# A change to a kernel

A Trainium2 kernel in raw Bass. Each change is traced through the code before it is run; then its result is given, and at the end why.

## The inputs

From the reference program:

~~~python
kernel_name = 'mk_seq_preln_d1_jaxref_r8_18ed53'
~~~

The reference program's inputs, by name, type and shape:

~~~text
L0_attn_x: float32 [4, 512, 128]
L0_attn_W_kqv: float32 [128, 384]
L0_attn_m: float32 [16, 1, 1]
L0_ffn_Wqkv: float32 [6, 128, 3072]
L0_ffn_q_scale: float32 [6, 64]
L0_ffn_k_scale: float32 [6, 64]
L0_ffn_Wo: float32 [6, 1024, 128]
L0_ffn_ln_g: float32 [6, 128]
L0_ffn_ln_b: float32 [6, 128]
L0_ffn_W1: float32 [6, 128, 682]
L0_ffn_b1: float32 [6, 682]
L0_ffn_W2: float32 [6, 341, 128]
L0_ffn_b2: float32 [6, 128]
~~~

## The kernel

This version passes the check below. Parts that the changes do not touch are left out, as marked.

~~~python
from contextlib import ExitStack
import numpy as np
import concourse.bass as bass
from concourse import mybir
F32 = mybir.dt.float32
F32R = mybir.dt.float32r
BF16 = mybir.dt.bfloat16
ALU = mybir.AluOpType
ACT = mybir.ActivationFunctionType
AX_X = mybir.AxisListType.X
P = 128
SEQS, TOK, D = 4, 512, 128
CHUNKS = TOK // P
HEADS = 16
GLOBAL_DIM = D // HEADS
GROUP = 4
SLOT = P // GROUP
MAX_ROW = 3 * GLOBAL_DIM + 4
GROUPS = SEQS * GROUP
STEPS = 2 * CHUNKS
DEPTH = 6
DIM_HEAD = 64
INNER = HEADS * DIM_HEAD
PAIRS = INNER // P
WINDOW = 32
# ... lines 26 to 30 left out
GPB = HEADS // GROUP
HALF_HEAD = DIM_HEAD // 2
FFN = int(D * 4 * 2 / 3)
FFN_TILES = [(j * P, min(P, FFN - j * P)) for j in range(-(-FFN // P))]
NF = len(FFN_TILES)
BODIES = DEPTH * SEQS
LN_EPS = 1e-5
MASKED = -1e30
NORM_SHIFT = 20
# ... lines 40 to 43 left out
def rotary_constants():
# ... lines 45 to 51 left out
    scale = base[None, :] ** power[:, None]
    scale = np.concatenate([scale, scale], -1).astype(np.float32)
# ... lines 54 to 57 left out
def shape_constants():
# ... lines 59 to 64 left out
    first = near.copy()
# ... lines 66 to 68 left out
    masks = np.concatenate([by_rows(np.eye(HALF_P)), by_rows(first), by_rows(near), np.eye(P)], 1).astype(np.float32)
# ... lines 70 to 93 left out
LOW_Q, LOW_K, SIGN_Q, SIGN_K, M_HI_Q, M_LO_Q, M_HI_K, M_LO_K, C_EPS, C_TINY, C_SHIFT, C_ZERO = range(12)
def build_program(nc, x, w_kqv, m, w_qkv, q_scale, k_scale, w_o, ln_g, ln_b, w_1, b_1, w_2, b_2,
                  rotary, masks, blocks, wide, out):
    with ExitStack() as ctx:
        def sb(name, shape, dt=F32):
            return ctx.enter_context(nc.sbuf_tensor(name, shape, dt))
        def sem(name):
            return ctx.enter_context(nc.semaphore(name))
        ring = [ctx.enter_context(nc.psum_tensor(f"ring{i}", [P, 2, 512], F32)) for i in range(4)]
        bank = [ring[i // 2][:, i % 2, :] for i in range(8)]
# ... lines 104 to 113 left out
        eye, mean_w, head_ones = (wide_sb[:, i * P:(i + 1) * P] for i in range(3))
        q_pos = wide_sb[:, 3 * P:3 * P + TOK]
        k_pos = wide_sb[:, 3 * P + TOK:3 * P + 2 * TOK]
        def const(i, rows=P):
            return wide_sb[0:rows, 3 * P + 2 * TOK + i:3 * P + 2 * TOK + i + 1]
        zero = const(C_ZERO)
# ... lines 120 to 125 stand in the diff
        x_tok = sb("x_tok", [P, SEQS * CHUNKS, D])
        state = sb("state", [P, SEQS * TOK])
        w_hi = sb("w_hi", [P, 3 * INNER], F32R)
        w_lo = sb("w_lo", [P, 3 * INNER], F32R)
        wqk_hi, wqk_lo = (w[:, 0:2 * INNER].rearrange("p (t g x n) -> p t g x n", t=2, g=GPB, x=2) for w in (w_hi, w_lo))
        wv_hi, wv_lo = (w[:, 2 * INNER:3 * INNER] for w in (w_hi, w_lo))
        w_raw = sb("w_raw", [P, 2, 3, P])
        wo_sb = sb("wo_sb", [P, 2 * GPB, D])
        w1_raw = sb("w1_raw", [P, 2 * FFN])
        w1_hi = sb("w1_hi", [P, 2 * FFN], F32R)
        w1_lo = sb("w1_lo", [P, 2 * FFN], F32R)
        w2_sb = sb("w2_sb", [P, NF, D])
        parts_sb = sb("parts_sb", [P, 4, TOK], F32R)
        xs_hi, xs_lo, y_hi, y_lo = (parts_sb[:, i, :] for i in range(4))
# ... lines 140 to 143 left out
        by_cos = sb("by_cos", [P, 2, 2, TOK])
        by_sin = sb("by_sin", [P, 2, 2, TOK])
        rotated = by_cos
# ... lines 147 to 152 left out
        o_feat = sb("o_feat", [P, 2 * GPB, TOK])
# ... lines 154 to 156 left out
        sq_f = sb("sq_f", [P, TOK])
        rstd_f = q_pos
        y_f = sq_f
        gates = sb("gates", [P, NF, TOK])
        mask_raw = by_cos[:].rearrange("p a b t -> p (a b t)")[:, 0:2 * HALF_P + 4 * NEAR + P]
# ... lines 162 to 168 left out
        add_k = by_cos[:].rearrange("p a b t -> p (a b) t")
# ... lines 170 to 185 left out
        ka = [w1_hi[:, 0:TOK], w1_lo[:, 0:TOK], ka_more[:, 0, :], ka_more[:, 1, :]]
# ... lines 187 to 197 left out
        v0 = sem("dve_setup")
# ... lines 199 to 227 left out
        a_x1 = sem("g_x_residual")
        a_yt = sem("g_y_turned")
        a_state = sem("g_state_ready")
        s_xs = sem("xs_ready")
        s_xhi = sem("xs_hi_written")
# ... lines 233 to 238 stand in the diff
        s_ln = [sem("q_ln"), sem("k_ln")]
        s_r = [sem("q_rnorm"), sem("k_rnorm")]
        s_fin = [sem("q_final"), sem("k_final")]
        s_v = sem("v_proj")
        s_ve = sem("v_out")
# ... lines 244 to 260 left out
        f_mean = sem("f_mean")
        f_cen = sem("f_cen")
        f_sq = sem("f_sq")
        f_var = sem("f_var")
        f_ln = sem("f_ln")
# ... lines 266 to 269 left out
        f_h = sem("f_h")
        f_he = sem("f_he")
# ... lines 272 to 277 left out
        O_BANK, TURN_BANK = bank[6], bank[7]
# ... lines 279 to 300 left out
        TURNS = turn_order()
        NORMS = [x for x in TURNS if x[0] in "xy"]
# ... lines 303 to 306 left out
        def _(sp):
# ... lines 308 to 317 left out
            sp.dma_start(rot_sb[:], rotary).then_inc(s_par, 16)
# ... lines 319 to 333 left out
            def load_w2(l):
# ... lines 335 to 338 left out
                sp.dma_start(w2_sb[0:FFN_TILES[-1][1], NF - 1, :], w_2[l, (NF - 1) * P:FFN, :]).then_inc(s_w2, 16)
            def body(g, l_rest=None, l_next=None):
                for p in range(PAIRS):
                    if l_next is not None:
                        if p == 0:
                            sp.wait_ge(s_w, PAIRS * l_next - 1)
                            load_pair(l_next, 0)
                        if p + 1 < PAIRS:
                            sp.wait_ge(s_w, PAIRS * l_next + p)
                            load_pair(l_next, p + 1)
                    if l_rest is not None:
                        if p == 0:
                            load_w1(l_rest)
                        if p == 2:
                            load_wo(l_rest)
                        if p == PAIRS - 1:
                            load_w2(l_rest)
# ... lines 356 to 359 left out
            with nc.allow_non_contiguous_dma("per-feature parameters, once"):
# ... lines 361 to 368 left out
                for k, off in enumerate((FFN, 0)):
                    for j, (at, n) in enumerate(FFN_TILES):
                        sp.dma_start(b1_sb[0:n, k * NF + j, :], b_1[:, off + at:off + at + n].rearrange("l d -> d l")
# ... lines 372 to 375 left out
            def layer(l, first=False, last=False):
                body(SEQS * l, l_rest=None if first else l)
                with sp.Fori(1, SEQS - 1) as s:
                    body(SEQS * l + s)
                body(SEQS * l + SEQS - 1, l_next=None if last else l + 1)
            layer(0, first=True)
            with sp.Fori(1, DEPTH - 1) as l:
                layer(l)
            layer(DEPTH - 1, last=True)
# ... lines 385 to 390 left out
        PARAM_LOADS = 1 + 4 * GROUP + 3 + 2 * NF
        CONST_LOADS = 4 + 4
        @block.gpsimd
        def _(pool):
            pool.memset(m_col[:], 0.0).then_inc(s_zero, 1)
            def split_pair(l, pair):
# ... lines 397 to 405 left out
                for half in range(2):
                    pool.tensor_tensor(hi_half[:, :, half, :, :], raw_half[:, :, half, :, :],
                                       zero.unsqueeze(2).unsqueeze(3).to_broadcast([P, 2, 2, HALF_HEAD]), ALU.add)
                pool.tensor_tensor(wv_hi[:, own], raw[:, V_W, :], zero.to_broadcast([P, P]), ALU.add).then_inc(p_hi, 1)
# ... lines 410 to 415 left out
            def sum_squares(n, i):
                pool.wait_ge(s_sq[i], n + 1)
                if not (isinstance(n, int) and n == 0):
                    pool.wait_ge(s_n2[i], n)
# ... lines 420 to 426 stand in the diff
                pool.wait_ge(f_x, ready)
                pool.tensor_tensor(scratch[0:HALF, 1:2], zero[0:HALF, :], zero[0:HALF, :], ALU.add)
                at = (g % SEQS) * TOK
                src = (state[0:HALF, bass.ds(at, TOK)], state[HALF:P, bass.ds(at, TOK - 1)])
# ... lines 431 to 433 left out
                pool.tensor_tensor(scratch[0:HALF, 1:2], zero[0:HALF, :], zero[0:HALF, :], ALU.add)
# ... lines 435 to 438 left out
            def shift_tokens(f):
                pool.wait_ge(f_mid, f + 1)
                if not (isinstance(f, int) and f == 0):
                    pool.wait_ge(f_cen, f)
                pool.tensor_tensor(scratch[0:HALF, 1:2], zero[0:HALF, :], zero[0:HALF, :], ALU.add)
                at = (f % SEQS) * TOK
                pool.tensor_copy(x_sh[0:HALF, :], state[0:HALF, bass.ds(at, TOK)])
                pool.tensor_copy(x_sh[HALF:P, 1:TOK], state[HALF:P, bass.ds(at, TOK - 1)]).then_inc(f_sh, 1)
                pool.wait_ge(f_sh, f + 1)
            def split_w1(l):
                pool.wait_ge(s_w1, 16 * (l + 1))
                if isinstance(l, int) and l == 0:
                    pool.wait_ge(f_x, 1)
                else:
                    pool.wait_ge(f_h, 2 * NF * SEQS * l)
                pool.tensor_tensor(w1_hi[:], w1_raw[:], zero.to_broadcast([P, 2 * FFN]), ALU.add).then_inc(p_w1, 1)
                pool.wait_ge(p_w1, l + 1)
                pool.tensor_tensor(w1_lo[:], w1_raw[:], w1_hi[:].bitcast(F32), ALU.subtract).then_inc(s_w1s, 1)
            def body(g, age=2, l_next=None, last=False):
                for grp in range(GPB):
                    n = GPB * g + grp
                    if grp == 1 and age > 0:
                        shift_tokens(g - 1)
                    if not (last and grp == GPB - 1):
                        for i in range(2):
                            sum_squares(n + 1, i)
                        for i in range(2):
                            rotate(n + 1, i)
                        if grp in (0, 2):
                            pool.wait_ge(s_rot[1], n + 2)
                    if grp == 2 and not last:
                        pool.wait_ge(s_p[1], GPB * (g + 1))
                        pool.wait_ge(s_v, V_HALF * (2 * g + 2))
                        shifted_input(g + 1, 1 if age < 2 else g - 1)
                    if l_next is not None:
                        pool.wait_ge(s_p[1], n + 1)
                        pool.wait_ge(s_v, V_HALF * (2 * g + (1 if grp < GPB // 2 else 2)))
                        for pair in (2 * grp, 2 * grp + 1):
                            split_pair(l_next, pair)
                        if grp == 0:
                            pool.wait_ge(s_w, PAIRS * l_next + 2)
            pool.wait_ge(s_const, 16 * CONST_LOADS)
            def split_group(g, k):
                j = 2 * g + k
                pool.wait_ge(a_hi, j + 1)
                pool.tensor_tensor(part_hi[:], part_hi[:], (add_q, add_k)[k][:, g % GROUP, :], ALU.add).then_inc(a_mix, 1)
# ... lines 485 to 497 left out
            def layer(l, first=False, last=False):
                body(SEQS * l, age=0 if first else 2)
                body(SEQS * l + 1, age=1 if first else 2)
                split_w1(l)
                body(SEQS * l + 2)
                body(SEQS * l + SEQS - 1, l_next=None if last else l + 1, last=last)
# ... lines 504 to 509 left out
        def _(pe):
            def three(dst, lhs, rhs, stop=True):
                (lh, ll), (rh, rl) = lhs, rhs
                pe.matmul(dst, lh, rh, start=True, stop=False)
                pe.matmul(dst, lh, rl, start=False, stop=False)
                return pe.matmul(dst, ll, rh, start=False, stop=True)
# ... lines 516 to 521 left out
            def turn_bank_free(what, i):
                at = TURNS.index((what, i))
                if at > 0:
                    old, n = TURNS[at - 1]
# ... lines 526 to 548 left out
            def scores_by_query(g, i):
# ... lines 550 to 554 left out
                dst = ring_pair(1, g, i)
# ... lines 556 to 571 left out
            def scores_by_key(g, i):
# ... lines 573 to 577 left out
                dst = ring_pair(2, g, i)
# ... lines 579 to 613 left out
            for g in range(GROUPS + 2):
                s, grp = divmod(g, GROUP)
                new, old, last = g < GROUPS, 0 < g <= GROUPS, g > 1
# ... lines 617 to 632 left out
                for i in range(3, STEPS):
# ... lines 634 to 637 left out
                    if old:
                        scores_by_key(g - 1, i - 2)
                    if old and i == 5:
                        attend_global(g - 1, 0)
                    if old and i == 7:
# ... lines 643 to 649 left out
                if old:
# ... lines 651 to 658 left out
            def q_bank_free(n, g, grp, age):
                if not (isinstance(n, int) and n == 0):
                    pe.wait_ge(s_ln[0], n)
                if grp == 0:
                    pe.wait_ge(s_ve, V_HALF * (2 * g + 1))
                if grp == 1:
                    pe.wait_ge(s_ve, V_HALF * (2 * g + 1) + 2)
                    if age > 1:
                        pe.wait_ge(f_gelu, NF * g - NF - 1)
                if grp == 2:
                    pe.wait_ge(s_ve, V_HALF * (2 * g + 2))
                    if age > 0:
                        pe.wait_ge(f_cen, g)
                if grp == 3 and age > 0:
                    pe.wait_ge(f_ln, g)
            def k_bank_free(n, g, grp, age):
                if not (isinstance(n, int) and n == 0):
                    pe.wait_ge(s_ln[1], n)
# ... lines 677 to 679 left out
                        pe.wait_ge(f_part, g)
                if grp == 1:
                    pe.wait_ge(s_ve, V_HALF * (2 * g + 1) + 3)
                    if age > 0:
                        pe.wait_ge(f_mid, g)
# ... lines 685 to 691 stand in the diff
                        pe.wait_ge(f_x, g)
            def project(n, g, grp, i):
                if i == 0:
                    pe.wait_ge(s_w, PAIRS * (g // SEQS) + 2 * grp + 2)
                    if grp == 0:
                        pe.wait_ge(s_xs, g + 1)
                for x in range(2):
                    mm = three(ring[2 + i][:, x, :], (wqk_hi[:, i, grp, x, :], wqk_lo[:, i, grp, x, :]), (xs_hi, xs_lo))
                mm.then_inc(s_p[i], 1)
            def norm2(n, i):
                pe.wait_ge(s_tab[i], n + 1)
                pe.wait_ge(s_ss[i], n + 1)
                pe.matmul(bank[4 + 2 * i], head_ones, sq_sum[:, i, :], start=True, stop=True).then_inc(s_n2[i], 1)
            def value_tile(g, half_, c, b):
# ... lines 706 to 709 left out
                three(bank[b], lhs, (wv_hi[:, at], wv_lo[:, at])).then_inc(s_v, 1)
            def upper_half(ap):
                return ap.bitcast(BF16)[:, 1::2]
            def max_scores(n, pair):
                if pair == 1:
                    pe.wait_ge(s_fin[0], n + 1)
                    pe.wait_ge(s_fin[1], n + 1)
                    if not (isinstance(n, int) and n == 0):
                        pe.wait_ge(s_lns, n)
                elif not (isinstance(n, int) and n == 0):
                    pe.wait_ge(s_nrm, n)
                heads = range(2 * pair, 2 * pair + 2)
                for b in range(2):
                    for e in range(2):
                        for r in heads:
                            pe.matmul(bank[r][half(e), 0:NEAR], eye_half[head_rows(r), b, :],
                                      (near_first, near_mask)[e][head_rows(r), b, :], start=(b == 0), stop=False)
                for c in range(CHUNKS):
                    for x in range(2):
                        for e in range(2):
                            for r in heads:
                                at = HALF_P * (2 * c + e)
                                mm = pe.matmul(bank[r][half(e), c * REACH:(c + 1) * REACH],
# ... lines 733 to 736 left out
            def turn_max(n):
                pe.wait_ge(s_mx, 2 * n + 2)
                for c in range(CHUNKS):
                    mm = pe.matmul(bank[3][:, c * P:(c + 1) * P], neg_max[:, c, :], eye16, start=True, stop=True)
                mm.then_inc(s_tm, 1)
            def turned_scores(n):
# ... lines 743 to 756 left out
                for e in range(2):
                    for r in range(GROUP):
                        row = slice(SLOT * r, SLOT * r + 1)
                        seen = neg_row[row, HALF_P * e:HALF_P * e + TOK].rearrange("p (c q) -> p c q", c=CHUNKS)
                        mm = pe.matmul(bank[r][half(e), 0:NEAR].rearrange("p (c q) -> p c q", c=CHUNKS),
                                       ones16[row, :], seen[:, :, 0:REACH], start=False, stop=True)
                mm.then_inc(s_st, 1)
            def attend_part(grp, x, e, dst, fresh):
                for i in range(CHUNKS):
# ... lines 766 to 768 left out
                    for r in range(GROUP):
                        head = GROUP * grp + r
                        first = head * DIM_HEAD + x * HALF_HEAD
                        w = ones32[half(e), :] if x == 2 else v_sb[half(e), i, first:first + HALF_HEAD]
                        yield (dst[head_rows(r), at:at + q], w, probs_t[half(e), r, i * REACH:i * REACH + q],
                               fresh and i == 0)
            def attend(n, g, grp, phase):
# ... lines 776 to 787 left out
                steps = list(zip(attend_part(grp, even, 0, bank[even], fresh[0]), attend_part(grp, odd, 1, bank[odd], fresh[1])))
                for at in range(0, len(steps), GROUP):
                    for side in range(2):
                        for step in steps[at:at + GROUP]:
                            dst, w, p, start = step[side]
                            mm = pe.matmul(dst, w, p, start=start, stop=True, skip_group_check=True)
                mm.then_inc((s_half, s_sums, s_o)[phase], 1)
            def out_proj(f, half_, part):
                l = f // SEQS
                if half_ == 0 and part == 0:
                    pe.wait_ge(s_wo, 16 * 2 * GROUP * (l + 1))
                for a in (GPB * half_ + 2 * part, GPB * half_ + 2 * part + 1):
                    mm = pe.matmul(bank[7], wo_sb[:, a, :], o_feat[:, a, :], start=(a % GPB == 0), stop=(a % GPB == GPB - 1))
                if part == 1:
                    mm.then_inc((f_wa, f_wb)[half_], 1)
            def mean(f):
                pe.wait_ge(f_sh, f + 1)
# ... lines 805 to 811 stand in the diff
                off = at + (FFN if i < NF else 0)
# ... lines 813 to 819 stand in the diff
                if tiles[0] == 0:
                    pe.wait_ge(f_he, NF * (f + 1))
                    pe.wait_ge(s_w2, 32 * (l + 1))
                for j in tiles:
                    n = FFN_TILES[j][1]
                    mm = pe.matmul(bank[7], w2_sb[0:n, j, :], gates[0:n, j, :], start=(j == 0), stop=(j == NF - 1))
                if tiles[-1] == NF - 1:
                    mm.then_inc(f_w2, 1)
            def body(g, age=2, last=False):
                f, old = g - 1, g - 2
                for grp in range(GPB):
                    n = GPB * g + grp
                    nxt = not (last and grp == GPB - 1)
                    gn, grp_n = (g, grp + 1) if grp + 1 < GPB else (g + 1, 0)
                    if grp == 2 and age > 1:
                        pe.wait_ge(f_he, NF * g - NF - 1)
                    max_scores(n, 1)
                    if grp == 0:
                        pe.wait_ge(s_ln[1], n + 1)
# ... lines 839 to 844 left out
                    if grp == 3 and nxt:
                        pe.wait_ge(s_ln[1], n + 1)
# ... lines 847 to 849 left out
                    if nxt:
# ... lines 851 to 853 left out
                    if nxt:
                        k_bank_free(n + 1, g, grp, age)
                        project(n + 1, gn, grp_n, 1)
                    turned_scores(n)
                    if nxt:
                        pe.wait_ge(s_tab[0], n + 2)
                    if grp == 0 and age > 1:
# ... lines 861 to 868 stand in the diff
                        norm2(n + 1, 0)
                    attend(n, g, grp, 0)
                    if grp == 0:
                        pe.wait_ge(s_ln[0], n + 2)
                        value_tile(g, 1, 1, 4)
# ... lines 874 to 879 stand in the diff
                    if nxt:
                        norm2(n + 1, 1)
                    if grp == 0 and age > 0:
# ... lines 883 to 890 stand in the diff
                        out_proj(g, 0, 0)
                    attend(n, g, grp, 1)
                    if grp == 0 and age > 0:
# ... lines 894 to 906 stand in the diff
                        pe.wait_ge(s_ln[1], n + 2)
                        up(old, 2)
                    if grp == 3 and nxt:
                        pe.wait_ge(s_ln[1], n + 2)
                        pe.wait_ge(s_ve, V_HALF * (2 * g + 2) + 1)
# ... lines 912 to 916 left out
            for i in range(2):
                pe.wait_ge(s_ln[i], 1)
            for c, b in enumerate((5, 4, 6, 7)):
                value_tile(0, 0, c, b)
            body(0, age=0)
            body(1, age=1)
            with pe.Fori(2, BODIES - 1) as g:
                body(g)
            body(BODIES - 1, last=True)
            f = BODIES - 1
            pe.wait_ge(s_nrm, GPB * (f + 1))
# ... lines 928 to 930 left out
            for i in range(NF):
                up(f - 1, i)
            pe.wait_ge(f_gelu, NF * f - 2)
            mean(f)
            pe.wait_ge(f_mid, f + 1)
            up(f - 1, 3)
            up(f - 1, 4)
            pe.wait_ge(f_gelu, NF * f)
            up(f - 1, 5)
            var(f)
            down(f - 1, range(NF))
            pe.wait_ge(f_ln, f + 1)
            for i in range(NF):
                up(f, i)
            pe.wait_ge(f_x, f + 1)
            up(f, 3)
            up(f, 4)
            pe.wait_ge(f_gelu, NF * (f + 1))
            up(f, 5)
            down(f, range(NF))
            pe.wait_ge(f_x, BODIES + 1)
            for i in range(SEQS * CHUNKS // 4):
                if i >= 2:
                    pe.wait_ge(o_e, 4 * (i - 1))
                for c in range(4):
                    mm = pe.transpose(bank[i % 2][:, c * P:(c + 1) * P], state[:, (4 * i + c) * P:(4 * i + c + 1) * P],
# ... lines 957 to 959 left out
        def _(act):
            def rstd_of(what, s):
                n = NORMS.index((what, s))
                act.wait_ge(a_mv, n + 1)
                act.activation(rstd, mean_var[:, :, 1], ACT.Ln, bias=const(C_EPS)).then_inc(a_ln, 1)
                act.wait_ge(a_ln, n + 1)
                act.activation(rstd, rstd, ACT.Exp, scale=-0.5).then_inc(a_rstd, 1)
# ... lines 967 to 972 left out
            def values_out(s):
                act.wait_ge(a_v, s + 1)
                for c in range(CHUNKS):
                    one = act.activation(v_slots[s % 2][c].rearrange("p (h r) -> p h r", r=SLOT)[:, :, 0:GLOBAL_DIM],
                                         TURN_BANK[:, c * P:(c + 1) * P].rearrange("p (h d) -> p h d", d=GLOBAL_DIM),
                                         ACT.Copy)
                one.then_inc(a_ve, 1)
            def scale_group(g, k):
# ... lines 981 to 984 left out
                act.activation(scaled[:], TURN_BANK[:], ACT.Identity, scale=const((LOW_Q, LOW_K)[k]))
                act.activation(part_hi[:].bitcast(F32R), TURN_BANK[:], ACT.Identity, scale=const((SIGN_Q, SIGN_K)[k])
# ... lines 987 to 1007 left out
            for g in range(GROUPS + 2):
                s, grp = divmod(g, GROUP)
                old = 0 < g <= GROUPS
# ... lines 1011 to 1014 left out
                for i in range(3 if old else 0):
# ... lines 1016 to 1018 left out
                if old:
# ... lines 1020 to 1024 left out
                for i in range(4, 6 if old else 4):
                    exps_global(g - 1, i)
                if grp == 2 and s > 0:
                    state_out(s - 1)
                for i in range(6, 8 if old else 6):
                    exps_global(g - 1, i)
                if grp == 0 and s + 1 < SEQS:
                    rstd_of("x", s + 1)
# ... lines 1033 to 1038 stand in the diff
                    act.wait_ge(s_ss[i], n)
                act.activation(sq[:, i, :, :], ring[2 + i][:], ACT.Square).then_inc(s_sq[i], 1)
            def rnorm(n, i):
                act.wait_ge(s_n2[i], n + 1)
                if not (isinstance(n, int) and n == 0):
                    act.wait_ge(s_fin[i], n)
                act.activation(r_norm[:, i, :], bank[4 + 2 * i], ACT.Ln, bias=const(C_TINY),
                               scale=float(2 ** NORM_SHIFT)).then_inc(s_ln[i], 1)
                act.wait_ge(s_ln[i], n + 1)
                act.activation(r_norm[:, i, :], r_norm[:, i, :], ACT.Exp, bias=const(C_SHIFT), scale=-0.5
                               ).then_inc(s_r[i], 1)
            def value_out(g, half_, c, b):
                if c == 0 and half_ == 1 and not (isinstance(g, int) and g == 0):
                    act.wait_ge(s_o, GPB * g)
                if c == 0 and half_ == 0 and not (isinstance(g, int) and g == 0):
                    act.wait_ge(s_o, GPB * g - GPB // 2)
                act.wait_ge(s_v, V_HALF * (2 * g + half_) + c + 1)
                act.activation(v_sb[:, c, half_ * INNER // 2:(half_ + 1) * INNER // 2], bank[b], ACT.Copy
                               ).then_inc(s_ve, 1)
            def exps(n):
                act.wait_ge(s_st, n + 1)
                if not (isinstance(n, int) and n == 0):
                    act.wait_ge(s_o, n)
                for pair in range(2):
                    act.activation(probs_t[:, 2 * pair:2 * pair + 2, :], ring[pair][:, :, 0:NEAR], ACT.Exp
                                   ).then_inc(s_e, 1)
            def invert_sums(n):
                act.wait_ge(s_sums, n + 1)
                if not (isinstance(n, int) and n == 0):
                    act.wait_ge(s_nrm, n)
                act.activation(inv_sums[:], bank[2], ACT.Ln).then_inc(s_lns, 1)
                act.wait_ge(s_lns, n + 1)
                act.activation(inv_sums[:], inv_sums[:], ACT.Exp, scale=-1.0).then_inc(s_sum, 1)
            def square_f(f):
                act.wait_ge(f_cen, f + 1)
# ... lines 1074 to 1080 stand in the diff
                l = f // SEQS
                act.preload_act_table(ACT.Gelu)
                for i, b in ((0, 5), (1, 4), (2, 6)):
                    n = FFN_TILES[i][1]
                    act.wait_ge(f_h, 2 * NF * f + i + 1)
# ... lines 1086 to 1092 stand in the diff
                    nxt = not (last and grp == GPB - 1)
                    if grp == 0:
                        value_out(g, 1, 0, 6)
                    if grp == 1:
                        value_out(g, 1, 2, 7)
                    if grp == 3 and nxt:
                        value_out(g + 1, 0, 0, 6)
                    if nxt:
                        square(n + 1, 0)
                        square(n + 1, 1)
                    exps(n)
                    if nxt:
                        rnorm(n + 1, 0)
                    if grp == 0:
                        value_out(g, 1, 1, 4)
                    if grp == 1:
                        value_out(g, 1, 3, 4)
                    if grp == 2 and age > 0:
                        rstd_ffn(f)
                    if grp == 3 and nxt:
                        value_out(g + 1, 0, 1, 5)
                        value_out(g + 1, 0, 2, 4)
                    if nxt:
                        rnorm(n + 1, 1)
                    invert_sums(n)
                    if grp == 0 and age > 1:
# ... lines 1119 to 1137 stand in the diff
            gelus(BODIES - 1)
        @block.vector
        def _(dve):
            dve.memset(wq_pad[:], 0.0).then_inc(v0, 1)
            dve.memset(wk_pad[:], 0.0).then_inc(v0, 1)
            dve.memset(neg_max[:], 0.0).then_inc(v0, 1)
            dve.memset(neg_row[:, TOK:TOK + HALF_P], 0.0)
            dve.memset(ones32[:], 1.0)
            dve.memset(ones16[:], 1.0).then_inc(v0, 1)
            dve.wait_ge(s_const, 16 * CONST_LOADS)
            dve.wait_ge(v0, 4)
            dve.tensor_copy(blocks_sb[:].rearrange("p a b c -> p (a b c)"), blocks_raw)
            dve.tensor_copy(mask_sb[:], mask_raw).then_inc(v0, 1)
            n = GLOBAL_DIM
            for w, at in ((wq_pad, P), (wk_pad, 0)):
                for k in range(3):
                    dst = w.rearrange("p (h r) -> p h r", r=SLOT)[:, :, k * n:(k + 1) * n]
                    dve.tensor_copy(dst, wkqv_sb[:, at:at + P].rearrange("p (h r) -> p h r", r=n)).then_inc(v0, 1)
            dve.tensor_copy(m_round[:], m_col[:]).then_inc(v0, 1)
            dve.wait_ge(v0, 12)
            dve.tensor_tensor(m_lo, m_col[:], m_round[:].bitcast(F32), ALU.subtract).then_inc(v0, 1)
            dve.wait_ge(v0, 13)
            for slots in v_slots[0] + v_slots[1]:
                dve.memset(slots, 0.0)
            dve.memset(row_max[:], 0.0).then_inc(v0, 1)
            dve.wait_ge(v0, 14)
# ... lines 1164 to 1166 left out
            for i, (hi_row, lo_row) in enumerate(((M_HI_Q, M_LO_Q), (M_HI_K, M_LO_K))):
                dve.tensor_scalar(m_cols[:, 4 * i:4 * i + 4], m_lo, const(lo_row), None, ALU.mult).then_inc(v0, 1)
                k += 1
                dve.wait_ge(v0, k)
                dve.scalar_tensor_tensor(out=m_cols[:, 4 * i:4 * i + 4], in0=m_round[:].bitcast(F32),
                                         scalar=const(hi_row), in1=m_cols[:, 4 * i:4 * i + 4],
                                         op0=ALU.mult, op1=ALU.add).then_inc(v0, 1)
                k += 1
                dve.wait_ge(v0, k)
            for i, (dst, pos) in enumerate(((add_q, q_pos), (add_k, k_pos))):
                for grp in range(GROUP):
                    one = dve.tensor_scalar(dst[:, grp, :], pos, m_cols[:, 4 * i + grp:4 * i + grp + 1], None, ALU.add)
            one.then_inc(a_m, 1)
            dve.wait_ge(a_m, 1)
            dve.wait_ge(s_x, 16)
            def mean_var_of(what, s):
# ... lines 1183 to 1185 left out
                for c in range(CHUNKS):
                    one = dve.bn_stats(stats[:, c, :], x_tok[:, s * CHUNKS + c, :])
                one.then_inc(a_stat, 1)
                dve.wait_ge(a_stat, n + 1)
                for c in range(CHUNKS):
                    one = dve.bn_aggr(mean_var[:, c, :], stats[:, c, :])
                one.then_inc(a_mv, 1)
            def normalise(what, s):
                n = NORMS.index((what, s))
                if n > 0:
                    old, old_s = NORMS[n - 1]
                    dve.wait_ge(a_xt if old == "x" else a_yt, old_s + 1)
                dve.wait_ge(a_rstd, n + 1)
                for c in range(CHUNKS):
                    one = dve.tensor_scalar(x_nrm[:, c, :], x_tok[:, s * CHUNKS + c, :],
                                            mean_var[:, c, 0:1], rstd[:, c:c + 1], ALU.subtract, ALU.mult)
                one.then_inc(a_xn, 1)
# ... lines 1203 to 1212 left out
            def heads_out(g):
# ... lines 1214 to 1219 left out
                dve.tensor_tensor(o_glob.rearrange("p c (h d) -> p c h d", h=HEADS)[:, :, heads, :],
                                  turned[:, :, :, 0:GLOBAL_DIM],
                                  g_inv[:].unsqueeze(3).to_broadcast([P, CHUNKS, GROUP, GLOBAL_DIM]),
                                  ALU.mult).then_inc(a_oe, 1)
            def add_residual(s):
                dve.wait_ge(a_oe, GROUP * (s + 1))
                xs_ = x_tok[:, s * CHUNKS:(s + 1) * CHUNKS, :]
                dve.tensor_tensor(xs_, xs_, o_glob, ALU.add).then_inc(a_x1, 1)
# ... lines 1228 to 1259 left out
            for part in (xs_hi, xs_lo):
                dve.memset(part[HALF:P, 0:1].bitcast(F32), 0.0).then_inc(v0, 1)
            dve.memset(x_sh[HALF:P, 0:1], 0.0).then_inc(v0, 1)
            dve.memset(q_fin[:, :, TOK:], 0.0).then_inc(v0, 1)
            dve.memset(k_fin[:, :, 0:WINDOW], 0.0).then_inc(v0, 1)
            dve.tensor_scalar(scales[:, :, 2, :], scales[:, :, 1, :], -1.0, None, ALU.mult).then_inc(v0, 1)
            dve.wait_ge(v0, 24)
# ... lines 1267 to 1282 stand in the diff
                if not (isinstance(n, int) and n == 0):
                    dve.wait_ge(s_st, n)
                dst = (q_fin[:, :, 0:TOK], k_fin[:, :, WINDOW:])[i]
                dve.scalar_tensor_tensor(out=dst, in0=r_norm[:, i, :].unsqueeze(1).to_broadcast([P, 2, TOK]),
                                         scalar=NORM_CAP, in1=rotated[:, i, :, :],
                                         op0=ALU.min, op1=ALU.mult).then_inc(s_fin[i], 1)
            def maxima(n):
                if not (isinstance(n, int) and n == 0):
                    dve.wait_ge(s_tm, n)
                for pair in (1, 0):
                    at = 2 * pair * SLOT
                    dve.wait_ge(s_s, 2 * n + 2 - pair)
                    dve.tensor_reduce(neg_max[:, :, at:at + SLOT + 1:SLOT].rearrange("p c h -> p h c"),
                                      ring[pair][:, :, 0:NEAR].rearrange("p h (c k) -> p h c k", c=CHUNKS),
                                      AX_X, ALU.max, negate=True).then_inc(s_mx, 1)
            def max_row(n):
                dve.wait_ge(s_tm, n + 1)
                if not (isinstance(n, int) and n == 0):
                    dve.wait_ge(s_st, n)
                dve.tensor_copy(neg_row[:, 0:TOK], bank[3]).then_inc(s_nm, 1)
            def normalise_out(n, grp):
                dve.wait_ge(s_sum, n + 1)
                dve.wait_ge(s_o, n + 1)
                dve.tensor_tensor(o_feat[:, 2 * grp:2 * grp + 2, :], ring[0][:],
                                  inv_sums[:].unsqueeze(1).to_broadcast([P, 2, TOK]), ALU.mult).then_inc(s_nrm, 1)
            def first_half(g):
                at = (g % SEQS) * TOK
                dve.wait_ge(f_wa, g + 1)
                dve.tensor_tensor(state[:, bass.ds(at, TOK)], bank[7], state[:, bass.ds(at, TOK)], ALU.add
                                  ).then_inc(f_part, 1)
            def mid(f):
# ... lines 1314 to 1316 left out
                dve.tensor_tensor(state[:, bass.ds(at, TOK)], bank[7], state[:, bass.ds(at, TOK)], ALU.add
                                  ).then_inc(f_mid, 1)
            def centre(f):
                dve.wait_ge(f_mean, f + 1)
                dve.tensor_tensor(x_cen[:], x_sh[:], bank[5], ALU.subtract).then_inc(f_cen, 1)
            def norm_ffn(f):
                l = f // SEQS
                dve.wait_ge(f_rstd, f + 1)
                shift = vecs[:, 1, bass.ds(l, 1)]
                dve.scalar_tensor_tensor(out=y_f[:], in0=x_cen[:], scalar=vecs[:, 0, bass.ds(l, 1)],
                                         in1=rstd_f, op0=ALU.mult, op1=ALU.mult).then_inc(f_y, 1)
                dve.wait_ge(f_y, f + 1)
                dve.tensor_scalar(y_hi, y_f[:], shift, None, ALU.add).then_inc(f_yhi, 1)
                dve.wait_ge(f_yhi, f + 1)
                dve.scalar_tensor_tensor(out=y_lo, in0=y_f[:], scalar=shift, in1=y_hi.bitcast(F32),
                                         op0=ALU.add, op1=ALU.subtract).then_inc(f_ylo, 1)
            def value(f, j):
                l = f // SEQS
# ... lines 1335 to 1341 stand in the diff
                l = f // SEQS
                at = (f % SEQS) * TOK
                dve.wait_ge(f_w2, f + 1)
                dve.wait_ge(f_mid, f + 1)
                dve.scalar_tensor_tensor(out=state[:, bass.ds(at, TOK)], in0=bank[7],
                                         scalar=vecs[:, 2, bass.ds(l, 1)], in1=state[:, bass.ds(at, TOK)],
                                         op0=ALU.add, op1=ALU.add).then_inc(f_x, 1)
            def body(g, age=2, last=False):
                f, old = g - 1, g - 2
# ... lines 1351 to 1378 stand in the diff
                final(0, i)
            body(0, age=0)
            body(1, age=1)
            with dve.Fori(2, BODIES - 1) as g:
                body(g)
            body(BODIES - 1, last=True)
            f = BODIES - 1
            mid(f)
            centre(f)
            for j in range(NF):
                value(f - 1, j)
            residual(f - 1)
            norm_ffn(f)
            for j in range(NF):
                value(f, j)
            residual(f)
            for i in range(SEQS * CHUNKS):
                dve.wait_ge(o_t, i // 4 + 1)
                dve.tensor_tensor(x_tok[:, i, :], x_tok[:, i, :], bank[(i // 4) % 2][:, (i % 4) * P:(i % 4 + 1) * P],
                                  ALU.add).then_inc(o_e, 1)
# ... lines 1399 to 1415 left out
~~~

## The check

Each version is built for the chip and then run in the instruction-level simulator with its race detector on. The run must end, and the outputs must be finite and agree with the reference within bounds. A version can fail by a data race, a semaphore race, a deadlock, NaN or inf, wrong values, a read of memory that it has not written, or a refusal by the build. The simulator fills memory that was never written with NaN and refuses most reads of bytes that still belong to an earlier tile.

## Change 1, to the kernel above

~~~diff
--- before.py
+++ after.py
@@ -120,6 +120,7 @@
         scratch = sb("scratch", [P, 2])
         rot_sb = sb("rot_sb", [P, 4, TOK])
         scales = sb("scales", [P, 2, 3, DEPTH])
+        tabs = sb("tabs", [P, 2, 2, 2, TOK])
         vecs = sb("vecs", [P, 3, DEPTH])
         b1_sb = sb("b1_sb", [P, 2 * NF, DEPTH])
         m_col = sb("m_col", [P, GROUP])
@@ -233,6 +234,7 @@
         s_p = [sem("q_proj"), sem("k_proj")]
         s_sq = [sem("q_squared"), sem("k_squared")]
         s_ss = [sem("q_squares_summed"), sem("k_squares_summed")]
+        s_lt = [sem("q_layer_tables"), sem("k_layer_tables")]
         s_tab = [sem("q_times_tables"), sem("k_times_tables")]
         s_rot = [sem("q_rotated"), sem("k_rotated")]
         s_n2 = [sem("q_norm2"), sem("k_norm2")]
@@ -420,7 +422,8 @@
                 pool.tensor_tensor(sq_sum[:, i, :], sq[:, i, 0, :], sq[:, i, 1, :], ALU.add).then_inc(s_ss[i], 1)
             def rotate(n, i):
                 pool.wait_ge(s_tab[i], n + 1)
-                pool.tensor_tensor(rotated[:, i, :, :], by_cos[:, i, :, :], by_sin[:, i, :, :], ALU.add
+                pool.tensor_tensor(rotated[:, i, 0, :], by_cos[:, i, 0, :], by_sin[:, i, 1, :], ALU.add)
+                pool.tensor_tensor(rotated[:, i, 1, :], by_cos[:, i, 1, :], by_sin[:, i, 0, :], ALU.add
                                    ).then_inc(s_rot[i], 1)
             HALF = D // 2
             def shifted_input(g, ready):
@@ -685,7 +688,7 @@
                     if age > 1:
                         pe.wait_ge(f_gelu, NF * g - NF)
                 if grp == 2 and age > 1:
-                    pe.wait_ge(f_he, NF * g - NF)
+                    pe.wait_ge(f_he, NF * g - NF - 1)
                 if grp == 3:
                     pe.wait_ge(s_ve, V_HALF * (2 * g + 2) + 1)
                     if age > 1:
@@ -805,7 +808,7 @@
                 pe.matmul(bank[5], mean_w, x_sh[:], start=True, stop=True).then_inc(f_mean, 1)
             def var(f):
                 pe.wait_ge(f_sq, f + 1)
-                pe.matmul(bank[5], mean_w, sq_f[:], start=True, stop=True).then_inc(f_var, 1)
+                pe.matmul(bank[4], mean_w, sq_f[:], start=True, stop=True).then_inc(f_var, 1)
             def up(f, i):
                 l = f // SEQS
                 at, n = FFN_TILES[i % NF]
@@ -813,7 +816,7 @@
                 if i == 0:
                     pe.wait_ge(f_ylo, f + 1)
                     pe.wait_ge(s_w1s, l + 1)
-                three(bank[(5, 4, 6, 7, 3, 6)[i]][0:n, :], (w1_hi[:, off:off + n], w1_lo[:, off:off + n]), (y_hi, y_lo)
+                three(bank[(5, 4, 6, 7, 3, 5)[i]][0:n, :], (w1_hi[:, off:off + n], w1_lo[:, off:off + n]), (y_hi, y_lo)
                       ).then_inc(f_h, 1)
             def down(f, tiles):
                 l = f // SEQS
@@ -861,8 +864,8 @@
                         up(old, 0)
                     if grp == 1 and age > 0:
                         mean(f)
-                    if grp == 2 and age > 0:
-                        var(f)
+                    if grp == 2 and age > 1:
+                        up(old, 5)
                     if grp == 3 and nxt:
                         value_tile(g + 1, 0, 1, 5)
                     if nxt:
@@ -874,6 +877,9 @@
                     if grp == 1:
                         pe.wait_ge(s_ln[0], n + 2)
                         value_tile(g, 1, 3, 4)
+                    if grp == 2 and age > 0:
+                        pe.wait_ge(s_ln[0], n + 2)
+                        var(f)
                     if grp == 3 and nxt:
                         pe.wait_ge(s_ln[0], n + 2)
                         value_tile(g + 1, 0, 2, 4)
@@ -883,8 +889,6 @@
                         out_proj(f, 1, 0)
                     if grp == 1 and age > 1:
                         up(old, 3)
-                    if grp == 2 and age > 1:
-                        down(old, (0, 1))
                     if grp == 3:
                         if last:
                             pe.wait_ge(f_x, g)
@@ -894,13 +898,13 @@
                         out_proj(f, 1, 1)
                     if grp == 1 and age > 1:
                         up(old, 4)
-                        pe.wait_ge(s_ln[1], n + 2)
-                        up(old, 5)
                     if grp == 2 and age > 1:
-                        down(old, (2,))
+                        down(old, (0, 1))
                     if grp == 3:
                         out_proj(g, 0, 1)
                     attend(n, g, grp, 2)
+                    if grp == 2 and age > 1:
+                        down(old, (2,))
                     if grp == 0 and age > 1:
                         pe.wait_ge(s_ve, V_HALF * (2 * g + 1) + 2)
                         up(old, 1)
@@ -1033,6 +1037,13 @@
                 if grp == 1 and s > 0:
                     rstd_of("y", s - 1)
             state_out(SEQS - 1)
+            def layer_tables(l, i):
+                if not (isinstance(l, int) and l == 0):
+                    act.wait_ge(s_tab[i], GPB * SEQS * l)
+                for part, x, factor in ((0, 0, 0), (0, 1, 1), (1, 0, 0), (1, 1, 2)):
+                    one = act.activation(tabs[:, i, part, x, :], rot_sb[:, 2 * i + part, :], ACT.Identity,
+                                         scale=scales[:, i, factor, bass.ds(l, 1)])
+                one.then_inc(s_lt[i], 1)
             def square(n, i):
                 act.wait_ge(s_p[i], n + 1)
                 if not (isinstance(n, int) and n == 0):
@@ -1074,7 +1085,7 @@
                 act.activation(sq_f[:], x_cen[:], ACT.Square).then_inc(f_sq, 1)
             def rstd_ffn(f):
                 act.wait_ge(f_var, f + 1)
-                act.activation(rstd_f, bank[5], ACT.Ln, bias=const(C_EPS)).then_inc(f_ln, 1)
+                act.activation(rstd_f, bank[4], ACT.Ln, bias=const(C_EPS)).then_inc(f_ln, 1)
                 act.wait_ge(f_ln, f + 1)
                 act.activation(rstd_f, rstd_f, ACT.Exp, scale=-0.5).then_inc(f_rstd, 1)
             def gelus(f):
@@ -1086,7 +1097,7 @@
                     act.activation(gates[0:n, i, :], bank[b][0:n, :], ACT.Gelu, bias=b1_sb[0:n, i, bass.ds(l, 1)]
                                    ).then_inc(f_gelu, 1)
                 act.preload_act_table_set(LN_EXP)
-            def body(g, age=2, last=False):
+            def body(g, age=2, l_next=None, last=False):
                 f, old = g - 1, g - 2
                 for grp in range(GPB):
                     n = GPB * g + grp
@@ -1119,19 +1130,29 @@
                         gelus(old)
                     if grp == 1 and age > 0:
                         square_f(f)
+                    if grp == 2 and l_next is not None:
+                        layer_tables(l_next, 0)
+                        layer_tables(l_next, 1)
                     if grp == 3 and nxt:
                         value_out(g + 1, 0, 3, 6)
+            act.wait_ge(v0, 24)
+            for i in range(2):
+                layer_tables(0, i)
             for i in range(2):
                 square(0, i)
             for i in range(2):
                 rnorm(0, i)
             for c, b in enumerate((5, 4, 6, 7)):
                 value_out(0, 0, c, b)
-            body(0, age=0)
-            body(1, age=1)
-            with act.Fori(2, BODIES - 1) as g:
-                body(g)
-            body(BODIES - 1, last=True)
+            def layer(l, first=False, last=False):
+                body(SEQS * l, age=0 if first else 2)
+                body(SEQS * l + 1, age=1 if first else 2)
+                body(SEQS * l + 2)
+                body(SEQS * l + SEQS - 1, l_next=None if last else l + 1, last=last)
+            layer(0, first=True)
+            with act.Fori(1, DEPTH - 1) as l:
+                layer(l)
+            layer(DEPTH - 1, last=True)
             gelus(BODIES - 2)
             square_f(BODIES - 1)
             rstd_ffn(BODIES - 1)
@@ -1267,16 +1288,13 @@
             dve.memset(scratch[:, 0:1], 0.0).then_inc(f_x, 1)
             def times_tables(n, l, i):
                 dve.wait_ge(s_sq[i], n + 1)
+                if l is not None:
+                    dve.wait_ge(s_lt[i], l + 1)
                 if not (isinstance(n, int) and n == 0):
                     dve.wait_ge(s_rot[i], n)
                     dve.wait_ge(s_fin[i], n)
-                cos, sin = rot_sb[:, 2 * i, :], rot_sb[:, 2 * i + 1, :]
-                for dst, x, factor, table in ((by_cos[:, i, 0, :], 0, 0, cos), (by_cos[:, i, 1, :], 1, 1, cos),
-                                              (by_sin[:, i, 0, :], 1, 2, sin), (by_sin[:, i, 1, :], 0, 0, sin)):
-                    one = dve.scalar_tensor_tensor(out=dst, in0=bank[4 + 2 * i + x],
-                                                   scalar=scales[:, i, factor, bass.ds(l, 1)], in1=table,
-                                                   op0=ALU.mult, op1=ALU.mult)
-                one.then_inc(s_tab[i], 1)
+                dve.tensor_tensor(by_cos[:, i, :, :], ring[2 + i][:], tabs[:, i, 0, :, :], ALU.mult)
+                dve.tensor_tensor(by_sin[:, i, :, :], ring[2 + i][:], tabs[:, i, 1, :, :], ALU.mult).then_inc(s_tab[i], 1)
             def final(n, i):
                 dve.wait_ge(s_r[i], n + 1)
                 dve.wait_ge(s_rot[i], n + 1)
@@ -1335,7 +1353,7 @@
                 n = FFN_TILES[j][1]
                 dve.wait_ge(f_h, 2 * NF * f + NF + j + 1)
                 dve.wait_ge(f_gelu, NF * (f + 1))
-                dve.scalar_tensor_tensor(out=gates[0:n, j, :], in0=bank[(7, 3, 6)[j]][0:n, :],
+                dve.scalar_tensor_tensor(out=gates[0:n, j, :], in0=bank[(7, 3, 5)[j]][0:n, :],
                                          scalar=b1_sb[0:n, NF + j, bass.ds(l, 1)], in1=gates[0:n, j, :],
                                          op0=ALU.add, op1=ALU.mult).then_inc(f_he, 1)
             def residual(f):
@@ -1351,28 +1369,31 @@
                 for grp in range(GPB):
                     n = GPB * g + grp
                     nxt = not (last and grp == GPB - 1)
-                    l = (g if grp + 1 < GPB else g + 1) // SEQS
+                    l = None if grp + 1 < GPB else (g + 1) // SEQS
                     maxima(n)
                     max_row(n)
                     if nxt:
                         times_tables(n + 1, l, 0)
                         times_tables(n + 1, l, 1)
+                    if grp == 1 and age > 0:
+                        centre(f)
+                    if grp == 2 and age > 1:
+                        value(old, 2)
+                    if nxt:
                         final(n + 1, 0)
                         final(n + 1, 1)
                     if grp == 0 and age > 0:
                         mid(f)
-                    if grp == 1 and age > 0:
-                        centre(f)
                     if grp == 1 and age > 1:
-                        for j in range(NF):
-                            value(old, j)
+                        value(old, 0)
+                        value(old, 1)
                     if grp == 2 and age > 0:
                         norm_ffn(f)
-                    if grp == 2 and age > 1:
-                        residual(old)
                     if grp == 3:
                         first_half(g)
                     normalise_out(n, grp)
+                    if grp == 2 and age > 1:
+                        residual(old)
             for i in range(2):
                 times_tables(0, 0, i)
             for i in range(2):
~~~

### Trace

1. The diff, hunk by hunk.
 - New SBUF `tabs` [P,2,2,2,512], 16 KiB per partition. New semaphores `s_lt`.
 - `rotate`: two Pool adds with the `by_sin` halves crossed.
 - `k_bank_free` grp 2: threshold on `f_he` becomes NF*g-NF-1.
 - `var`: bank 5 to bank 4. `up(f,5)`: bank 6 to bank 5.
 - PE body, grp 2: `up(old,5)` takes the place of `var`, `var` comes after `s_ln[0]`, and `down` moves later. Grp 1 loses `up(old,5)` and its `s_ln[1]` wait.
 - ACT: `layer_tables`, `rstd_ffn` reads bank 4, body grouped by layer, new wait on `v0`.
 - DVE: `times_tables` uses `tabs`; `value` j=2 reads bank 5; `centre`, `value` and `residual` move.

2. Space and semaphores. `tabs` adds 16384 bytes. Many allocations stand in left-out lines (`sq`, `v_sb`, `probs_t` and others), so no total can be formed. This stays an open risk and is no finding.

3. Rotary arithmetic. Formerly `by_sin` half 0 held x1·(-s1)·sin and half 1 held x0·s0·sin. Now `tabs[:, i, 1, 0]` is sin·scale 0 and `tabs[:, i, 1, 1]` is sin·scale 2, so half 0 is x0·s0·sin and half 1 is x1·(-s1)·sin. The adds `by_cos 0 + by_sin 1` and `by_cos 1 + by_sin 0` give the same values. Each add reads and writes its own half of `by_cos` in place. Only the second increments `s_rot`. Each Q7 core takes its share of the second add after its share of the first, and completion needs all eight cores, so the second covers the first.

4. Who writes `tabs` first? ACT after `act.wait_ge(v0, 24)`. Count of `v0`: 4 after `ones16`, 5 masks, 11 after six copies, 12, 13, 14, four more in the m_cols loop make 18, then six make 24, the last on the `scales` negation. That instruction reads `scales`, one of the once-loaded parameters. The wait for those loads is in left-out lines, as is whether it covers `rot_sb`; the old DVE code read `rot_sb` right after the same point. `times_tables(0, 0, i)` then waits `s_lt[i] >= 1`.

5. Rewriting of `tabs`. In body g = 4l+3, grp 2, n = 16l+14. ACT waits `s_tab[i] >= 16(l+1)`, which means tables for n up to 16l+15 are done. DVE does `times_tables(n+1)` = 16l+15 in its own grp 2, needing only `square(n+1)`, which ACT issued earlier in grp 2. No cycle. The next reader is n = 16l+16 at grp 3, with l = (g+1)//4, waiting `s_lt >= l+1`, the new layer's count. For l=0: count 2. For the last layer `l_next` is None and no reader follows. This holds.

6. ACT loop shape: layer 0, Fori l=1..4, layer 5, bodies 0..23, ages 0, 1, then 2. It matches the other engines.

7. Bank 5 in the steady body. `up(old,5)` follows `pe.wait_ge(s_tab[0], n + 2)`, so projection n+1 has been read by ACT (via `s_sq`) and DVE. The mean of grp 1 was covered by `f_cen >= g` in `q_bank_free` grp 2. `value(old,2)` reads bank 5; the next writer is the grp 3 projection. Between them `down(old,(0,1))` waits `f_he >= 3(old+1)`, which `value(old,2)` completes. Closed.

8. Bank 4 in the steady body. `var(f)` follows `pe.wait_ge(s_ln[0], n + 2)`, so the Ln of `norm2` has read the bank. The grp 3 projection waits `f_ln >= g`. Closed.

9. Banks 7, 3 and 6. `value(old,0)` and `value(old,1)` in grp 1 bring `f_he` to 3old+2 = 3g-4, exactly the new threshold; bank 6 no longer holds tile 5 and its gelu is covered by `f_gelu >= 3g-3`. `down` writes bank 7 after `norm2(n+1,1)` waited `s_tab[1]`. `residual(old)` makes `f_x` = old+2 = g (the `scratch` memset gave the first 1), which grp 3 waits on. PE issues `down(old,(2,))` after attend phase 2 and DVE calls `residual` after `normalise_out`, so no cycle arises.

10. Does `norm_ffn(f)` overwrite `y_hi` while `up(old,5)` still reads it? DVE runs `value(old,2)` first, which waits `f_h >= 6old+6`. Closed. `split_w1` waits f_h = 24l, met by body 4l+1 grp 2. DVE's `centre` ahead of `final` needs `mean(f)`, which PE issues after `s_tab[0]`, already given. No deadlock.

11. The tail, f = 23, which the diff does not touch although `up` and `var` changed banks. PE runs:
 - `up(22, 0..2)` into banks 5, 4, 6
 - `pe.wait_ge(f_gelu, NF * f - 2)` = 67: gelu tile 0 has read bank 5
 - `mean(f)` into bank 5
 - `pe.wait_ge(f_mid, f + 1)`, then `up(f-1,3)` into 7 and `up(f-1,4)` into 3
 - `pe.wait_ge(f_gelu, NF * f)` = 69
 - `up(f-1,5)`, now into bank 5.
 The mean in bank 5 is read by DVE: `dve.tensor_tensor(x_cen[:], x_sh[:], bank[5], ALU.subtract).then_inc(f_cen, 1)`.

12. Does anything put that read before `up(22,5)`? `f_mid >= 24` comes from `mid(f)`, which DVE issues before `centre(f)`. `f_gelu >= 69` comes from ACT's `gelus(22)`, whose waits are on `f_h` only; ACT waits on `f_cen` only later, in `square_f(23)`. `mean` itself waits `f_sh`, whose pool side needs `f_cen >= f`, the previous centre. `up(…,5)` has no wait of its own, since its waits stand under `if i == 0`. The first PE wait that implies `f_cen >= 24` is `f_sq` in `var(f)`, issued after `up(f-1,5)`. Formerly tile 5 went to bank 6, and `var` was the next bank 5 writer, so the old tail was ordered. Now a PE write and a DVE read of bank 5 are unordered. The Trainium skill's PSUM page says the hardware does not arbitrate such accesses: software must guard the bank.

13. Rest of the tail: `var(23)` into bank 4 follows f_gelu 69, safe. `down(22)` waits `f_he >= 69`, covering bank 5 before `up(23,0)`. `f_ln >= 24` covers bank 4 before `up(23,1)`. `up(23,5)` follows `f_gelu >= 72`. These hold.

14. Weighing. Steady state, tables and counts hold; build space cannot be summed. The missing order in the tail between `centre(23)` and `up(22,5)` on bank 5 exists on every schedule as an unordered pair, even if the read often wins in time. The forecast is a data race on PSUM bank 5 near the end of the run.

Verdict before the run: it fails with a data race (chance of passing: 8 in 100).

### Result

The version failed with a data race.

~~~text
PsumBankConflict: PSUM bank conflict (core 0): DVE READ(ring2) and the earlier PE WRITE(ring2) both use PSUM bank 5, partitions 0-31, and nothing orders them: the earlier instruction is PE instruction #31391 and engine DVE is only synchronized with PE instructions through #31382.
Prior Instruction I-10406 :  PE Matmult out=[dt.float32@ring2_set+512:[[1024, 85], [1, 512]]] in=[dt.float32r@parts_sb_set+1024:[[2048, 128], [1, 512]], dt.float32r@w1_lo_set+256:[[682, 128], [1, 85]]] start_tensor_calc=False stop_tensor_calc=True tile_size=(128, 128) tile_position=(0, 0)  update:S[f_h]++1
Current Instruction I-14216 : DVE TensorTensor wait:S[f_mean]>=24 out=[dt.float32@x_cen_set:[[512, 128], [1, 512]]] in=[dt.float32@x_sh_set:[[512, 128], [1, 512]], dt.float32@ring2_set+512:[[1024, 128], [1, 512]]] op=AluOpType.subtract  update:S[f_cen]++1
~~~

## Trying a fix

Step 12 found this fault: PE #31391, the last matmul of `up(f - 1, 5)`, writes bank 5 while `centre(23)`, waiting `f_mean` >= 24, reads it; DVE knows PE only through #31382. PE must wait for `f_cen` >= f + 1 before that tile.

~~~diff
--- before.py
+++ after.py
@@ -941,4 +941,5 @@
             up(f - 1, 4)
             pe.wait_ge(f_gelu, NF * f)
+            pe.wait_ge(f_cen, f + 1)
             up(f - 1, 5)
             var(f)
~~~

`centre(23)` increments `f_cen` to 24 once it has read bank 5, so tile 5 then follows the read. DVE reaches it after `mid(23)` and needs only `mean(23)`, which PE has already issued, so no cycle forms. The other tail uses of banks 4 and 5 are covered by `f_gelu`, `f_he`, `f_ln` and `f_ylo`. The build went through, which removes the space risk; what stays is a fault in left-out lines or wrong values at the end. Chance of passing: 91 in 100.

The patched version passed the check.

The run confirms that `pe.wait_ge(f_cen, f + 1)` cures the fault: the write of tile 5 now follows the read by `centre(23)`. The patched version was not run on a chip. The order is no more than the fault needs, since `var(f)`, next in PE's program, already follows `f_cen` through `f_sq`. It gives up the overlap of that one tail tile with the read and keeps the whole change.

## Why change 1 failed

The deciding rule comes from the Trainium skill's PSUM page: two engines' accesses to one bank × quadrant must be ordered by software. Before the change no new wait was needed, because PE's next write to that bank after the mean was `var(f)`, whose `f_sq` follows `f_cen`. By that page a chip is exposed too: overlap raises `PSUM_COLLISION` and spoils the read, and a late read would take tile 5 for the mean.

The trace in hindsight. The forecast was right. Steps 11 and 12 decided it, and their counts 67, 69 and 24 recount correctly.

Step 5 is false in "needing only `square(n+1)`": `times_tables` for 16l+15 also waits `s_rot[i]` and `s_fin[i]` >= 16l+15. Both come from the previous rotation and `final`, so no cycle follows. Step 3's "the same values" holds only up to rounding: the old code computed (x · scale) · table and the new one computes x · (scale · table), with the inner product rounded into `tabs`.

Step 2 left space open and step 4 left the parameter-load wait open, both over left-out lines. The failing version built and ran into its tail, and the patched version keeps `tabs` and passes, which settles the space doubt and shows no checker objection to the table loads. The trace named no second fault, and the passing run showed none.

To carry over. When a tile moves to another PSUM bank, recheck the hand-unrolled tail separately from the loop body: for the last use there by another engine of the same bank and quadrants, find a wait on that use's own semaphore, or on one that follows it, before the new write.
